# A change to a kernel

A Trainium2 kernel in raw Bass. Each change is traced through the code before it is run; then its result is given, and at the end why.

## The inputs

From the reference program:

~~~python
kernel_name = 'mk_gnn_resnorm_d2_gnn_r8_2a0757'
~~~

The reference program's inputs, by name, type and shape:

~~~text
x: float32 [12500, 128]
src: int32 [200000]
dst: int32 [200000]
edge_attr_128: float32 [200000, 128]
L0_gnn_W_l: float32 [128, 128]
L0_gnn_W_r: float32 [128, 128]
L0_gnn_att: float32 [4, 32]
L0_gnn_bias: float32 [128]
L0_gnn_ln_gamma: float32 [128]
L0_gnn_ln_beta: float32 [128]
L1_gnn_W1: float32 [128, 128]
L1_gnn_b1: float32 [128]
L1_gnn_W2: float32 [128, 128]
L1_gnn_b2: float32 [128]
~~~

## The kernel

This version passes the check below. Parts that the changes do not touch are left out, as marked.

~~~python
from contextlib import ExitStack
import concourse.bass as bass
from concourse import mybir
F32 = mybir.dt.float32
I32 = mybir.dt.int32
ALU = mybir.AluOpType
ACT = mybir.ActivationFunctionType
AX = mybir.AxisListType
P = 128
D = 128
H = 4
C = D // H
T = 8
G = P * T
U = 4
UP = 10
R = 5
HC = C + 1
WC = H * HC + H
NA = 56
DW = D + H
BIG = 2.0 ** 112
GAT_SLOPE, MLP_SLOPE, EPS = 0.2, 0.01, 1e-5
SOFT_LINKS = 8
# ... lines 25 to 30 stand in the diff
    def __add__(self, n):
        return Group(self.j, self.c + n, self.u)
    def times(self, a, b=0):
        return a * self.c + b if self.j is None else self.j * (self.u * a) + (a * self.c + b)
    def use(self, a, b, ring=U):
        at = a * (self.c // ring) + b
        return at if self.j is None else self.j * (a * (self.u // ring)) + at
    def at_least(self, n):
        return self.j is not None or self.c >= n
def node_loop(eng, pairs, stages):
    def steps(j, numbers):
        for c in numbers:
            for stage, lag in stages:
                if j is not None or 0 <= c - lag < pairs:
                    stage(Group(j, c - lag, UP))
    steps(None, range(UP))
    with eng.Fori(0, pairs // UP - 1) as j:
        steps(j, range(UP, 2 * UP))
    steps(None, range(pairs, pairs + max(lag for _, lag in stages)))
def sweep(eng, groups, step, ends=None, layer=0, back=1):
    def part(tag, j, first, steps, lo, n):
        regs = []
        if ends is not None:
            regs = [eng.alloc_register(f"ends{layer}_{tag}_{k}") for k in range(2 * n)]
            eng.load(regs, ends[0:1, bass.ds(2 * first if j is None else j * (2 * U), 2 * n)])
# ... lines 56 to 67 left out
def wait_alone(eng, waits, sem, value):
    eng.wait_ge(sem, value)
    eng.sem_inc(waits, 1)
class Chain:
# ... lines 72 to 78 left out
    def link(self, ins):
        self.mark(ins)
        self.eng.wait_ge(self.sem, self.base + self.n)
def build(nc, a, out, edges, groups, blocks):
    nodes = blocks * P
    pairs = blocks // 2
    assert groups % U == 0 and groups > U and pairs % UP == 0 and pairs > UP
    assert edges % T == 0 and 0 < groups * G - edges < G
    ctx = ExitStack()
    with ctx:
        def sb(name, shape, dt=F32):
            return ctx.enter_context(nc.sbuf_tensor(name, shape, dt))
        def pb(name, shape):
            return ctx.enter_context(nc.psum_tensor(name, shape, F32))
        xl_table = nc.dram_tensor("xl_table", (nodes, DW), F32, kind="Internal").ap()
# ... lines 94 to 101 left out
        w_lr = sb("w_lr", [P, 2 * D + H])
        w1, w2 = sb("w1", [P, D]), sb("w2", [P, D])
        att = sb("att", [P, D])
        att_col = sb("att_col", [P, 1])
        att_heads = sb("att_heads", [P, NA])
# ... lines 107 to 112 stand in the diff
        first_f = sb("first_f", [1, groups])
        ones = sb("ones", [1, P])
        spans = sb("spans", [1, 2 * groups], I32)
        xr = sb("xr", [P, blocks + 1, D])
        sums = sb("sums", [P, blocks, WC])
        e_self = sb("e_self", [P, blocks, H])
        src_idx = [sb(f"src_idx{s}", [P, T], I32) for s in range(U)]
        rows = [sb(f"rows{s}", [P, T, DW]) for s in range(U)]
        dst_near = [sb(f"dst_near{s}", [P, T + 2], I32) for s in range(U)]
        dst_row = [sb(f"dst_row{s}", [P, G + T], I32) for s in range(U)]
        xr_win = [sb(f"xr_win{s}", [P, D]) for s in range(U)]
        xr_more = sb("xr_more", [P, D])
        node_of = [sb(f"node_of{s}", [P, G]) for s in range(2)]
        edge_of = [sb(f"edge_of{s}", [P, T, P]) for s in range(2)]
        relu_h = [sb(f"relu_h{s}", [P, T, D]) for s in range(2)]
        prod = sb("prod", [P, T, D])
        wmsg = [sb(f"wmsg{s}", [P, T, WC]) for s in range(2)]
        win = sb("win", [P, WC])
# ... lines 131 to 150 left out
        lr_bank = [t[:, :, :].rearrange("p t d -> p (t d)").rearrange("p (b k) -> p b k", b=2) for t in ph]
        firsts_bank = pA[0][:, 0:groups]
        pool_waits, pe_waits, v_waits, sp_waits, act_waits = (
            nc.alloc_semaphore(n) for n in ("pool_waits", "pe_waits", "v_waits", "sp_waits", "act_waits"))
        sems = {}
        def S(name):
# ... lines 157 to 166 stand in the diff
        x1_pair = x1_table.rearrange("(q b p) d -> q p b d", b=2, p=P)
        out_pair = out.rearrange("(q b p) d -> q p b d", b=2, p=P)
        xr_pairs = xr_table[0:nodes, :].rearrange("(q b p) d -> q p b d", b=2, p=P)
        sums_blocks = sums_table[0:nodes, :].rearrange("(j b p) k -> j p b k", b=2 * UP, p=P)
        def slots(t, width=D):
            flat = t[:, 0:G].bitcast(F32) if t in dst_row else \
                t[:, :, :].rearrange("p t d -> p (t d)") if len(t.shape) == 3 else t[:, :]
            return [flat[:, k:k + 2 * width].rearrange("p (b d) -> p b d", b=2)
                    for k in range(0, G - 2 * width + 1, 2 * width)]
# ... lines 176 to 178 left out
        ring_w = (slots(edge_of[0], DW) + slots(edge_of[1], DW))[0:R]
        ring_c = (slots(node_of[0]) + slots(node_of[1]))[0:R]
        ring_d = (slots(dst_row[0]) + slots(dst_row[1]))[0:R]
# ... lines 182 to 184 left out
        xr_pair, e_self_pair, sums_pair = split(xr[:, 0:blocks, :]), split(e_self), split(sums)
        def heads_of(t):
            return t.rearrange("p b (h c) -> p b h c", h=H)
        def two(t):
            return t[:, :].unsqueeze(1).to_broadcast([P, 2, D])
# ... lines 190 to 216 stand in the diff
                pool.wait_ge(S("ident0"), 1)
                pool.affine_select(out=ident[:, :], in_=ident[:, :], compare_op=ALU.not_equal, fill=1.0,
                                   base=0, pattern=[[-1, P]], channel_multiplier=1).then_inc(S("ident_ready"), 1)
# ... lines 220 to 235 stand in the diff
                        pe.wait_ge(S("xT_ready"), q.times(1, -1))
                    for b in range(2):
                        ins = pe.transpose((pT1, pT2)[q.c % 2][:, b * P:(b + 1) * P], ring_x[q.c % (2 * R)][:, b, :],
                                           ident[:, :])
                    ins.then_inc(S("x_taken"), 1)
# ... lines 241 to 249 stand in the diff
                                        start=True, stop=True)
                    ins.then_inc(S("lr_ready"), 1)
                node_loop(pe, pairs, [(across, 0), (product, 1)])
                pe.wait_ge(S("first_ready"), 1)
# ... lines 254 to 259 stand in the diff
                    act.wait_ge(S("x_taken"), q.times(1, 1))
# ... lines 261 to 279 stand in the diff
                def link(ins):
                    nonlocal done
# ... lines 282 to 288 stand in the diff
                v.memset(carry_b[:, :], -BIG)
                v.wait_ge(S("iota_ready"), 2)
                v.tensor_copy(node_row[:, :], iota_i[:, :])
                link(v.tensor_copy(node_id[:, :], ids_i[:, :]))
                link(v.tensor_scalar(first_row[:, :], node_row[0:1, :], 0.0, None, ALU.is_equal))
                v.wait_ge(S("ends_in"), 32)
                pair_of = [t[:, :].rearrange("o (g k) -> o g k", k=2) for t in (ends_i, spans)]
                link(v.tensor_copy(spans[:, :], ends_i[:, :]))
                v.memset(ones[:, :], 1.0)
# ... lines 298 to 339 stand in the diff
            sp.dma_start(dst_row[s][:, 0:G + 2], bass.AP(a["dst"].tensor, g.times(G), [[0, P], [1, G + 2]]))\
              .then_inc(S(f"row_in0{s}"), 16)
        with nc.Block() as block:
            @block.sync
            def _(sp):
                base, n, n_more = (sp.alloc_register(r) for r in ("sp_base", "sp_n", "sp_n_more"))
                sp.reg_mov(n_more, 0)
                def window(first):
                    rows_at = sp.snap(first, min_val=0, max_val=nodes - 1)
                    return bass.AP(xr_table.tensor, rows_at * D, [[D, P], [1, D]])
                def step(g, near):
                    if g.j is None and g.c >= groups:
# ... lines 352 to 356 left out
                    sp.reg_mov(base, span[0])
                    def further():
                        sp.reg_add(base, base, P)
                        sp.reg_add(n_more, n_more, 1)
                        wait_alone(sp, sp_waits, S("xr_more_used"), sp.snap(n_more, min_val=1, max_val=1 << 20))
                        sp.dma_start(xr_more[:, :], window(base)).then_inc(S("xr_more_in"), 16)
                    further_windows(sp, n, span, further)
                sweep(sp, groups, step, spans)
            @block.gpsimd
            def _(pool):
                with pool.Fori(0, groups // U) as j:
                    for s in range(U):
                        wait_alone(pool, pool_waits, S(f"src_in0{s}"), j * 16 + 16)
                        for t in range(T):
                            pool.indirect_dma_start(rows[s][:, t, :], None, xl_table[:, :],
                                                    bass.IndirectOffsetOnAxis(ap=src_idx[s][:, t:t + 1], axis=0))\
                                .then_inc(S(f"gathered0{s}"), 16)
            @block.tensor
            def _(pe):
# ... lines 376 to 380 left out
                pe.sem_inc(S("xr_more_used"), 1)
                pe.sem_inc(S("node_more_used"), 1)
                pe.sem_inc(S("edge_more_used"), 1)
                def sources(g):
                    s, h = g.c % U, ph[g.c % 2]
                    wait_alone(pe, pe_waits, S(f"gathered0{s}"), g.use(16 * T, 16 * T))
                    if g.at_least(2):
# ... lines 388 to 391 left out
                def targets(g, span):
# ... lines 393 to 397 left out
                    def further():
# ... lines 399 to 404 left out
                        pe.sem_inc(S("node_more_used"), 1)
                    further_windows(pe, n, span, further)
                    pe.wait_ge(S(f"xr_in{s}"), g.use(16, 16))
# ... lines 408 to 410 left out
                def attend(g):
                    if g.at_least(1):
                        pe.wait_ge(S("shifted_ready"), g.times(1, 0))
                    out_t = logit_all.rearrange("p (h t) -> p t h", t=T)
                    for t in range(T):
                        if t % 4 == 0:
                            pe.wait_ge(S("relu_ready"), g.times(2, 1 + t // 4))
                        pe.matmul(out_t[:, t, :], relu_h[0][:, t, :], att_heads[:, :], start=(t == 0), stop=False)
                    linear = rows[g.c % U][:, :, D:DW].rearrange("p t h -> p h t")
                    pe.matmul(by_head(logit), ident[:, :], linear, start=False, stop=True).then_inc(S("logit_ready"), 1)
                def sum_up(g, span):
# ... lines 422 to 428 left out
                    def further():
# ... lines 430 to 434 left out
                        pe.sem_inc(S("summed"), 1)
# ... lines 436 to 440 left out
                def pick_last(g):
                    wait_alone(pe, pe_waits, S("win_ready"), count(n_win))
                    pe.matmul(pick, last_node[:, g.c % U:g.c % U + 1], win[:, :], start=True, stop=True)\
# ... lines 444 to 446 left out
                pe.matmul(pA[1][:, 256:512], ident[:, :], w_lr[:, 0:256], start=True, stop=True)
                def step(g, near):
                    more = not (g.j is None and g.c >= groups)
                    beyond = not (g.j is None and g.c + 1 >= groups)
                    if not g.at_least(1):
# ... lines 452 to 467 left out
                    if g.at_least(1):
# ... lines 469 to 471 left out
                    if g.at_least(1):
# ... lines 473 to 475 left out
            def _(act):
# ... lines 477 to 480 left out
                zeros = bass.AP(sums_table.tensor, 0, [[WC, P], [P * WC, blocks + 1], [1, WC]])
                act.dma_start(zeros, win[:, :].unsqueeze(1).to_broadcast([P, blocks + 1, WC]))\
                   .then_inc(S("win_out"), 16)
                def relu(g):
                    for half, k in enumerate(range(0, T, 4)):
                        h = ph[g.c % 2][:, k:k + 4, :]
                        act.wait_ge(S("h_ready"), g.times(2, half + 1))
                        act.activation(relu_h[0][:, k:k + 4, :], h, ACT.Relu, scale=1.0 - GAT_SLOPE)\
                           .then_inc(S("relu_ready"), 1)
                def keep(span):
                    def visit(k):
# ... lines 492 to 495 left out
                        act.activation(win[:, :], pA[k][:, 0:WC], ACT.Copy).then_inc(S("win_ready"), 1)
                        act.wait_ge(S("win_ready"), count(n_win))
                        at = act.snap(node, min_val=0, max_val=nodes - 1)
                        act.dma_start(bass.AP(sums_table.tensor, at * WC, [[WC, P], [1, WC]]), win[:, :])\
# ... lines 500 to 506 left out
                def step(g, near):
                    if not g.at_least(1):
                        relu(g)
                    if not (g.j is None and g.c + 1 >= groups):
                        relu(g + 1)
                    if g.at_least(1):
                        keep(near(g + -1))
                    if not (g.j is None and g.c >= groups):
# ... lines 515 to 522 left out
            def _(v):
# ... lines 524 to 528 left out
                for s in range(U):
                    v.sem_inc(S(f"rows_free0{s}"), 1)
                v.sem_inc(S("dst_taken0"), U)
                soft, hide = Chain(v, S("soft_chain")), Chain(v, S("hide_chain"))
                def node_one_hot(g):
                    s = g.c % U
                    first, ids = first_node[:, s:s + 1], dst_row[s][:, 1:1 + G]
                    v.wait_ge(S(f"row_in0{s}"), g.use(16, 16))
                    hide.at(g.times(HIDE_LINKS))
                    hide.link(v.tensor_tensor(first, node_id[:, 0:1], dst_row[s][:, 1:2], ALU.add))
                    if g.at_least(2):
# ... lines 540 to 542 left out
                def further_one_hots(g, span):
                    s = g.c % U
                    first, ids = first_node[:, s:s + 1], dst_row[s][:, 1:1 + G]
                    def further():
                        v.reg_add(n_hide, n_hide, 1)
                        wait_alone(v, v_waits, S("node_more_used"), count(n_hide))
                        v.tensor_scalar(first, first, float(P), None, ALU.add).then_inc(S("more_chain"), 1)
# ... lines 550 to 554 left out
                    v.tensor_tensor(last_node[:, s:s + 1], first, dst_row[s][:, G:G + 1], ALU.is_equal)
                def prepare(g):
                    s = g.c % U
                    soft.at(g.times(SOFT_LINKS))
                    v.wait_ge(S(f"near_in0{s}"), g.use(16, 16))
                    soft.link(v.tensor_scalar(dst_big[:, :], dst_near[s][:, :], BIG, None, ALU.mult))
                    v.tensor_tensor(by_head(step_pen)[:, :, 1:T], dst_big[:, 1:T].unsqueeze(1).to_broadcast([P, H, T - 1]),
                                    dst_big[:, 2:T + 1].unsqueeze(1).to_broadcast([P, H, T - 1]), ALU.subtract)
                    v.tensor_scalar(pen_first[:, :], dst_big[:, 1:T + 1], dst_big[:, 0:1], -1.0,
                                    ALU.subtract, ALU.mult)
                    v.tensor_scalar(pen_last[:, :], dst_big[:, 1:T + 1], dst_big[:, T + 1:T + 2], None, ALU.subtract)
                    v.tensor_tensor(is_last[:, :], dst_big[:, 1:T + 1], dst_big[:, 2:T + 2], ALU.not_equal)
                    ahead = dst_row[s][0:H, 0:G].rearrange("h (p e) -> h e p", e=T)[:, 0:2, :]
                    behind = dst_row[s][0:H, T:G + T].rearrange("h (p e) -> h e p", e=T)[:, 0:2, :]
                    soft.link(v.tensor_tensor(row_pen[:, :, :], ahead, behind, ALU.subtract))
                    soft.link(v.tensor_scalar(row_pen[:, :, :], row_pen[:, :, :], BIG, None, ALU.mult))
                    assert soft.n == PREPARE_LINKS
                def maxima(g):
                    soft.at(g.times(SOFT_LINKS), PREPARE_LINKS)
                    v.wait_ge(S("logit_ready"), g.times(1, 1))
                    soft.link(v.tensor_tensor_scan(fwd[:, :], step_pen[:, 0:H * T], logit, -BIG,
                                                   ALU.add, ALU.max))
                    v.tensor_tensor_scan(run[:, ::-1], step_pen[:, :0:-1], fwd[:, ::-1], -BIG,
                                         ALU.add, ALU.max).then_inc(S("run_ready"), 1)
                def weigh(g):
# ... lines 580 to 582 left out
                    v.tensor_tensor(heads[:, :, :, 0:C], rows[s][:, :, 0:D].rearrange("p t (h c) -> p t h c", h=H),
                                    heads[:, :, :, C:HC].to_broadcast([P, T, H, C]), ALU.mult)\
                     .then_inc(S(f"rows_free0{s}"), 1)
                    if g.at_least(1):
                        v.wait_ge(S("picked"), g.times(1, 0))
                        by = lambda t: t[0:1, 0:H * HC].rearrange("o (h k) -> o h k", k=HC)
                        v.tensor_tensor(by(carried), by(pick), r_exp[0:1, :].unsqueeze(2).to_broadcast([1, H, HC]),
                                        ALU.mult)
                def across(g):
                    v.wait_ge(S("ends_across"), g.times(1, 1))
                    soft.link(v.tensor_copy(carry_f[:, 0:1], carry_f[:, P:P + 1]))
                    v.tensor_tensor_scan(carry_f[:, 1:P + 1], row_pen[:, 0, :], pT1[0:H, 0:P], carry_f[:, 0:1],
                                         ALU.add, ALU.max)
                    v.tensor_tensor_scan(carry_b[:, P - 1::-1], row_pen[:, 1, ::-1], pT1[0:H, 2 * P - 1:P - 1:-1],
                                         -BIG, ALU.add, ALU.max).then_inc(S("carry_ready"), 1)
                def edge_one_hot(g, span):
# ... lines 599 to 605 left out
                    def further():
                        v.reg_add(n_sum, n_sum, 1)
                        wait_alone(v, v_waits, S("edge_more_used"), count(n_sum))
                        v.tensor_scalar(dst_rel[:, :], dst_rel[:, :], -float(P), None, ALU.add)\
# ... lines 610 to 615 left out
                def shift(g):
                    w = wmsg[g.c % 2]
                    v.wait_ge(S("carry_back"), g.times(1, 1))
                    v.tensor_tensor(from_f[:, :, :], pT2[:, 0:H].unsqueeze(2).to_broadcast([P, H, T]),
                                    pen_first[:, :].unsqueeze(1).to_broadcast([P, H, T]), ALU.add)
                    soft.link(v.tensor_tensor(from_b[:, :, :], pT2[:, H:2 * H].unsqueeze(2).to_broadcast([P, H, T]),
                                              pen_last[:, :].unsqueeze(1).to_broadcast([P, H, T]), ALU.add))
                    soft.link(v.tensor_tensor(top[:, :, :], from_f[:, :, :], by_head(run), ALU.max))
                    soft.link(v.tensor_tensor(top[:, :, :], top[:, :, :], from_b[:, :, :], ALU.max))
                    v.tensor_tensor(w[:, :, H * HC:WC], top[:, :, :].rearrange("p h t -> p t h"),
                                    is_last[:, :].unsqueeze(2).to_broadcast([P, T, H]), ALU.mult)
# ... lines 627 to 631 left out
                def step(g, near):
                    last = g + -1
                    more = not (g.j is None and g.c >= groups)
                    if not g.at_least(1):
# ... lines 636 to 641 left out
                    if not (g.j is None and g.c + 1 >= groups):
                        further_one_hots(g + 1, near(g + 1))
                    if g.at_least(1):
# ... lines 645 to 647 left out
                    if g.at_least(1):
# ... lines 649 to 651 left out
                    if not (g.j is None and g.c + 2 >= groups):
                        node_one_hot(g + 2)
                    if not (g.j is None and g.c + 1 >= groups):
                        prepare(g + 1)
                sweep(v, groups, step, spans)
        end_phase()
        stat = [sb(f"stat{s}", [P, 2, 12]) for s in range(R)]
        def layer_norm(tag, bank, result):
# ... lines 660 to 668 left out
            def root(act, q):
                s = stat[q.c % R]
                act.wait_ge(S(f"{tag}_var"), q.times(1, 1))
                act.activation(s[:, :, 8], s[:, :, 7], ACT.Sqrt, bias=eps[:, 0:1]).then_inc(S(f"{tag}_std"), 1)
            def invert(v, q):
# ... lines 674 to 677 left out
                v.scalar_tensor_tensor(s[:, :, 10], s[:, :, 6], -1.0, s[:, :, 9], ALU.mult, ALU.mult)\
                 .then_inc(S(f"{tag}_offset"), 1)
            def scale(act, q):
                s = stat[q.c % R]
                act.wait_ge(S(f"{tag}_offset"), q.times(1, 1))
                for b in range(2):
                    ins = act.activation(result(q)[:, b, :], bank(q)[:, b * D:(b + 1) * D], ACT.Identity,
                                         bias=s[:, b, 10:11], scale=s[:, b, 9:10])
                ins.then_inc(S(f"{tag}_normed"), 1)
            return stats, root, invert, scale
        node_m = relu_h[0][:, :, :].rearrange("p t d -> p (t d)")[:, 0:blocks * H].rearrange("p (b h) -> p b h", h=H)
        to_exp = prod[:, :, :].rearrange("p t d -> p (t d)")[:, 0:2 * blocks * H]\
            .rearrange("p (k b h) -> p k b h", k=2, h=H)
        xl_ring, agg_ring, self_ring, norm_ring, x1_ring = ring_a, ring_b, ring_c, ring_d, ring_e
        with nc.Block() as block:
# ... lines 693 to 697 left out
            def _(sp):
                for k in range(pairs // UP):
                    sp.dma_start(sums[:, 2 * UP * k:2 * UP * (k + 1), :], sums_blocks[k]).then_inc(S("sums_in"), 16)
                def load(q):
                    s, s2 = q.c % R, q.c % (2 * R)
                    if q.at_least(2 * R):
                        sp.wait_ge(S("out_added"), q.times(1, 1 - 2 * R))
                    sp.dma_start(ring_x[s2], x_pair[q.times(1)]).then_inc(S(f"x_again{s2}"), 16)
                    if q.at_least(R):
                        sp.wait_ge(S("self_made"), q.times(1, 1 - R))
                    sp.dma_start(xl_ring[s], xl_again[q.times(1)]).then_inc(S(f"xl_again{s}"), 16)
                node_loop(sp, pairs, [(load, 0)])
            @block.gpsimd
            def _(pool):
                pool.memset(xr[:, :, :], 0.0)
                pool.wait_ge(S("merged"), 1)
                def from_self(q):
                    s = q.c % R
                    pool.wait_ge(S(f"xl_again{s}"), q.use(16, 16, R))
                    if q.at_least(R):
                        pool.wait_ge(S("all_added"), q.times(1, 1 - R))
                    pool.tensor_tensor(heads_of(self_ring[s]), heads_of(xl_ring[s]),
                                       e_self_pair[:, q.times(1)].unsqueeze(3).to_broadcast([P, 2, H, C]), ALU.mult)\
                        .then_inc(S("self_made"), 1)
                def by_gamma(q):
                    pool.wait_ge(S("na_normed"), q.times(1, 1))
                    pool.tensor_tensor(norm_ring[q.c % R], norm_ring[q.c % R], two(gamma), ALU.mult)\
                        .then_inc(S("gamma_made"), 1)
                node_loop(pool, pairs, [(from_self, 0), (by_gamma, 2)])
            @block.tensor
            def _(pe):
# ... lines 729 to 732 left out
                def combine(q):
                    s, s2 = q.c % R, q.c % (2 * R)
                    pe.wait_ge(S(f"x_again{s2}"), q.use(16, 16, 2 * R))
                    pe.wait_ge(S("self_made"), q.times(1, 1))
                    pe.wait_ge(S("agg_made"), q.times(1, 1))
                    if q.at_least(2):
                        pe.wait_ge(S("na_normed"), q.times(1, -1))
                    add_up((pT1, pT2)[q.c % 2], [ring_x[s2], two(bias), agg_ring[s], self_ring[s]])\
                        .then_inc(S("all_added"), 1)
                def residual(q):
                    pe.wait_ge(S("gamma_made"), q.times(1, 1))
                    if q.at_least(2):
                        pe.wait_ge(S("nb_normed"), q.times(1, -1))
                    add_up(pA[q.c % 2], [ring_x[q.c % (2 * R)], two(beta), norm_ring[q.c % R]])\
                        .then_inc(S("out_added"), 1)
                node_loop(pe, pairs, [(combine, 0), (residual, 3)])
            @block.scalar
            def _(act):
                act.wait_ge(S("merge_in"), 1)
                act.activation(to_exp, to_exp, ACT.Exp).then_inc(S("merge_exp"), 1)
                def scale_first(q):
                    if q.at_least(R):
                        act.wait_ge(S("out_added"), q.times(1, 1 - R))
                    scale_a(act, q)
                def finish(q):
                    s = q.c % R
                    if q.at_least(R):
                        act.wait_ge(S(f"x1_out{s}"), q.use(16, 0, R))
# ... lines 761 to 763 left out
                node_loop(act, pairs, [(scale_first, 2), (lambda q: root_a(act, q), 1),
                                       (finish, 5), (lambda q: root_b(act, q), 4)])
                for s in range(R):
                    act.wait_ge(S(f"x1_out{s}"), 16 * (pairs // R))
            @block.vector
            def _(v):
                n = 0
                def link(ins):
                    nonlocal n
                    n += 1
                    ins.then_inc(S("merge_chain"), 1)
                    v.wait_ge(S("merge_chain"), n)
                den = sums[:, :, 0:H * HC].rearrange("p b (h k) -> p b h k", k=HC)[:, :, :, C]
                peak = sums[:, :, H * HC:WC]
                v.wait_ge(S("sums_in"), 16 * (pairs // UP))
                link(v.tensor_scalar(node_m, den, 0.0, -BIG, ALU.is_le, ALU.mult))
                link(v.tensor_tensor(peak, peak, node_m, ALU.add))
                link(v.tensor_tensor(node_m, peak, e_self[:, :, :], ALU.max))
# ... lines 782 to 784 left out
                link(v.tensor_tensor(node_m, den, to_exp[:, 0], ALU.mult))
                link(v.tensor_tensor(node_m, node_m, to_exp[:, 1], ALU.add))
                link(v.reciprocal(node_m, node_m))
                v.tensor_tensor(peak, to_exp[:, 0], node_m, ALU.mult)
                v.tensor_tensor(e_self[:, :, :], to_exp[:, 1], node_m, ALU.mult).then_inc(S("merged"), 1)
                v.wait_ge(S("merged"), 1)
                def aggregate(q):
# ... lines 792 to 794 left out
                    if q.at_least(R):
                        v.wait_ge(S("all_added"), q.times(1, 1 - R))
                    v.tensor_tensor(heads_of(agg_ring[q.c % R]), num, scale, ALU.mult).then_inc(S("agg_made"), 1)
# ... lines 798 to 803 left out
                node_loop(v, pairs, [(aggregate, 0), (lambda q: invert_a(v, q), 2), (stats_first, 1),
                                     (lambda q: invert_b(v, q), 5), (stats_second, 4)])
        end_phase()
# ... lines 807 to 813 left out
        attr = [dst_row[s][:, 0:G].bitcast(F32).rearrange("p (t d) -> p t d", t=T) for s in range(U)]
        banks = [t[:, 0:P] for t in (pA[0], pA[1], pT1, pT2)]
        more_bank, row_bank = ph[0][:, 0, :], ph[1][:, 0, :]
        with nc.Block() as block:
            @block.sync
            def _(sp):
                sp.dma_start(dst_all, bass.AP(a["dst"].tensor, 1, [[T, P], [G, groups], [1, T]])).then_inc(S("dsts_in"), 16)
                def load(g, parts=P):
                    s = g.c % U
                    sp.wait_ge(S("neigh_summed"), g.times(1, 1))
                    sp.dma_start(src_idx[s][:, :], bass.AP(a["src"].tensor, g.times(G), [[T, P], [1, T]]))\
                      .then_inc(S(f"src_in1{s}"), 16)
                    src = bass.AP(a["edge_attr"].tensor, g.times(G * D), [[T * D, parts], [1, T * D]])
                    sp.dma_start(attr[s][0:parts].rearrange("p t d -> p (t d)"), src).then_inc(S(f"attr_in{s}"), 16)
                with sp.Fori(0, groups // U - 1) as j:
                    for s in range(U):
                        load(Group(j, s))
                for n in range(groups - U, groups):
                    load(Group(None, n), min(P, -(-(edges - n * G) // T)))
            @block.gpsimd
            def _(pool):
                with pool.Fori(0, groups // U) as j:
                    for s in range(U):
                        wait_alone(pool, pool_waits, S(f"src_in1{s}"), j * 16 + 16)
                        for t in range(T):
                            pool.indirect_dma_start(rows[s][:, t, 0:D], None, x1_table[:, :],
                                                    bass.IndirectOffsetOnAxis(ap=src_idx[s][:, t:t + 1], axis=0))\
                                .then_inc(S(f"gathered1{s}"), 16)
            @block.tensor
            def _(pe):
                n, n_sum = pe.alloc_register("pe1_n"), pe.alloc_register("pe1_n_sum")
                pe.reg_mov(n_sum, 0)
                pe.sem_inc(S("neigh_summed"), U)
# ... lines 847 to 852 left out
                def step(g, near):
                    if g.j is None and g.c >= groups:
# ... lines 855 to 860 left out
                    wait_alone(pe, pe_waits, S(f"attr_in{s}"), g.use(16, 16))
                    wait_alone(pe, pe_waits, S(f"gathered1{s}"), g.use(16 * T, 16 * T))
# ... lines 863 to 868 left out
            def _(v):
# ... lines 870 to 872 left out
                v.sem_inc(S("added"), U)
# ... lines 874 to 878 left out
                def nodes_from(first):
                    return neigh_t[:, bass.ds(v.snap(first, min_val=0, max_val=nodes - 1), P)]
                def one_hot(of, rel):
                    return v.tensor_tensor(of, rel.unsqueeze(2).to_broadcast([P, T, P]),
                                           row_bank.unsqueeze(1).to_broadcast([P, T, P]), ALU.is_equal)
                def mark(g, span):
                    s = g.c % U
                    rel = rel_all[:, bass.ds(g.times(1), 1), :].rearrange("p g t -> p (g t)")
                    def further():
                        v.reg_add(n_sum, n_sum, 1)
                        v.reg_add(at, at, P)
                        v.tensor_scalar(rel_more, rel_more, -float(P), None, ALU.add).then_inc(S("rel_more"), 1)
# ... lines 891 to 893 left out
                        v.tensor_tensor(nodes_from(at), nodes_from(at), more_bank, ALU.add).then_inc(S("more_added"), 1)
# ... lines 895 to 901 left out
                def add(g, span):
                    v.wait_ge(S("neigh_summed"), g.times(1, U + 1))
                    v.tensor_tensor(nodes_from(span[0]), nodes_from(span[0]), banks[g.c % U], ALU.add)\
                     .then_inc(S("added"), 1)
                    v.wait_ge(S("added"), g.times(1, U + 1))
                def step(g, near):
                    if not (g.j is None and g.c >= groups):
                        mark(g, near(g))
                    if g.at_least(LAG):
                        add(g + -LAG, near(g + -LAG))
                sweep(v, groups, step, spans, 1, LAG)
        end_phase()
        h_ring, hT_ring, out_ring = ring_a, ring_c, ring_d
# ... lines 915 to 918 left out
        with nc.Block() as block:
# ... lines 920 to 922 left out
            def _(sp):
                def load(q):
                    s = q.c % (2 * R)
                    if q.at_least(2 * R):
                        sp.wait_ge(S("mlp_ready"), q.times(1, 1 - 2 * R))
                    sp.dma_start(ring_x[s], x1_pair[q.times(1)]).then_inc(S(f"x1_in{s}"), 16)
                node_loop(sp, pairs, [(load, 0)])
            @block.tensor
            def _(pe):
                def across(q):
                    s2 = q.c % (2 * R)
                    pe.wait_ge(S(f"x1_in{s2}"), q.use(16, 16, 2 * R))
                    if q.at_least(1):
# ... lines 936 to 939 left out
                def up(q):
                    pe.wait_ge(S("hT_made"), q.times(1, 1))
                    if q.at_least(2):
                        pe.wait_ge(S("z_ready"), q.times(1, -1))
                    pe.matmul((pT1, pT2)[q.c % 2][:, 0:2 * P], w1[:, :], hT_ring[q.c % R].rearrange("p b n -> p (b n)"),
# ... lines 945 to 958 left out
            def _(act):
                def add_b1(q):
# ... lines 961 to 963 left out
                    act.activation(h_ring[q.c % R], (pT1, pT2)[q.c % 2][:, 0:2 * P].rearrange("p (b n) -> p b n", b=2),
                                   ACT.Identity, bias=b1[:, 0:1]).then_inc(S("z_ready"), 1)
                def finish(q):
                    s = q.c % R
                    if q.at_least(R):
                        act.wait_ge(S(f"out{s}"), q.use(16, 0, R))
# ... lines 970 to 973 left out
                for s in range(R):
                    act.wait_ge(S(f"out{s}"), 16 * (pairs // R))
            @block.vector
            def _(v):
                def h_in(q):
# ... lines 979 to 981 left out
                    v.scalar_tensor_tensor(hT_ring[q.c % R], across_bank.rearrange("p (b n) -> p b n", b=2), 2.0,
                                           neigh_pair[:, q.times(1)], ALU.mult, ALU.add).then_inc(S("hT_made"), 1)
                def leaky(q):
                    v.wait_ge(S("z_ready"), q.times(1, 1))
                    v.scalar_tensor_tensor(h_ring[q.c % R], h_ring[q.c % R], MLP_SLOPE, h_ring[q.c % R],
                                           ALU.mult, ALU.max).then_inc(S("act_made"), 1)
# ... lines 988 to 991 left out
def kernel(**inputs):
# ... lines 993 to 996 left out
    src, dst = np.asarray(inputs["src"]), np.asarray(inputs["dst"])
    n, edges = x.shape[0], src.shape[0]
    blocks = -(-(n + 1) // (2 * UP * P)) * 2 * UP
    groups = -(-edges // (U * G)) * U
# ... lines 1001 to 1009 left out
    for name, of in (("W_l", "L0_gnn_W_l"), ("W_r", "L0_gnn_W_r"), ("bias", "L0_gnn_bias"), ("gamma", "L0_gnn_ln_gamma"),
                     ("beta", "L0_gnn_ln_beta"), ("W1", "L1_gnn_W1"), ("b1", "L1_gnn_b1"), ("W2", "L1_gnn_W2"),
                     ("b2", "L1_gnn_b2")):
# ... lines 1013 to 1020 left out
~~~

## The check

Each version is built for the chip and then run in the instruction-level simulator with its race detector on. The run must end, and the outputs must be finite and agree with the reference within bounds. A version can fail by a data race, a semaphore race, a deadlock, NaN or inf, wrong values, a read of memory that it has not written, or a refusal by the build. The simulator fills memory that was never written with NaN and refuses most reads of bytes that still belong to an earlier tile. The race detector takes semaphore waits and drains, with what follows from them, as order. Queue order serves between TensorE's matmuls and transposes, except in the row-tile case below; on another engine it does not order a compute instruction's write after an earlier compute instruction's read, whatever the distance. It also counts as data races, when nothing orders them, two engines on one PSUM bank and 32-partition quadrant, reads included; two matmuls from different row tiles of one tiling mode into one bank and quadrant; and two Pool instructions in which different Q7 cores both read or both write the same 16 partitions, the cores being counted from each operand's start partition. A wait on an engine's compute instruction covers its earlier compute instructions. Most reads of SBUF or PSUM bytes last written under another tensor's name are refused, padding included.

## Change 1, to the kernel above

~~~diff
--- before.py
+++ after.py
@@ -25,6 +25,7 @@
 PREPARE_LINKS = 3
 HIDE_LINKS = 1
 LAG = 3
+AHEAD = U - 1
 class Group:
     def __init__(self, j, c, u=U):
         self.j, self.c, self.u = j, c, u
@@ -107,6 +108,7 @@
         first_row = sb("first_row", [1, P])
         bias, gamma, beta, b2 = (sb(n, [P, D]) for n in ("bias", "gamma", "beta", "b2"))
         b1 = sb("b1", [P, 1])
+        one = sb("one", [P, 1])
         eps = sb("eps", [P, 1])
         ends_i = sb("ends_i", [1, 2 * groups], I32)
         firsts = sb("firsts", [P, groups])
@@ -157,10 +159,12 @@
             if name not in sems:
                 sems[name] = nc.alloc_semaphore(name)
             return sems[name]
-        def end_phase():
-            nc.clear_and_free_semaphores(list(sems.values()))
+        def end_phase(*kept):
+            ending = [n for n in sems if n not in kept]
+            nc.clear_and_free_semaphores([sems[n] for n in ending])
             nc.all_engine_barrier()
-            sems.clear()
+            for n in ending:
+                del sems[n]
         x_pair = a["x"].rearrange("(q b p) d -> q p b d", b=2, p=P)
         xl_pair = xl_table.rearrange("(q b p) d -> q p b d", b=2, p=P)
         xl_again = xl_table[:, 0:D].rearrange("(q b p) d -> q p b d", b=2, p=P)
@@ -190,27 +194,26 @@
         with nc.Block() as block:
             @block.sync
             def _(sp):
-                for t, n in ((w_lr[:, 0:D], "W_l"), (w_lr[:, DW:DW + D], "W_r"), (w1[:, :], "W1"), (w2[:, :], "W2")):
-                    sp.dma_start(t, a[n]).then_inc(S("consts_in"), 16)
-                sp.dma_start(att_col[:, :], a["att"].rearrange("(p o) -> p o", o=1)).then_inc(S("consts_in"), 16)
-                for t, n in ((att, "att"), (bias, "bias"), (gamma, "gamma"), (beta, "beta"), (b2, "b2")):
-                    sp.dma_start(t[:, :], a[n].partition_broadcast(P)).then_inc(S("consts_in"), 16)
-                sp.dma_start(b1[:, :], a["b1"].rearrange("(p o) -> p o", o=1)).then_inc(S("consts_in"), 16)
-                ends = a["dst"][1:1 + groups * G].rearrange("(o g e) -> o g e", o=1, e=G)
-                end_of = ends_i[:, :].rearrange("o (g k) -> o g k", k=2)
-                with nc.allow_non_contiguous_dma(reason="one number of each group"):
-                    sp.dma_start(end_of[:, :, 0:1], ends[:, :, 0:1]).then_inc(S("ends_in"), 16)
-                    sp.dma_start(end_of[:, :, 1:2], ends[:, :, G - 1:G]).then_inc(S("ends_in"), 16)
+                for t, n in ((w_lr[:, 0:D], "W_l"), (w_lr[:, DW:DW + D], "W_r")):
+                    sp.dma_start(t, a[n]).then_inc(S("products_in"), 16)
                 def load(q):
                     if q.at_least(2 * R):
                         sp.wait_ge(S("x_taken"), q.times(1, 1 - 2 * R))
                     s = q.c % (2 * R)
                     sp.dma_start(ring_x[s], x_pair[q.times(1)]).then_inc(S(f"x_in{s}"), 16)
                 def store(q):
+                    s = q.c % R
+                    sp.wait_ge(S("xl_ready"), q.times(1, 1))
+                    sp.dma_start(xl_pair[q.times(1)], ring_w[s]).then_inc(S(f"xl_out{s}"), 16)
                     sp.wait_ge(S("xr_ready"), q.times(1, 1))
                     sp.dma_start(xr_pairs[q.times(1)], xr_pair[:, q.times(1)]).then_inc(S("xr_out"), 16)
-                node_loop(sp, pairs, [(load, 0), (store, 8)])
+                node_loop(sp, pairs, [(load, 0), (store, 7)])
+                for g in range(AHEAD):
+                    sp.dma_start(src_idx[g][:, :], bass.AP(a["src"].tensor, g * G, [[T, P], [1, T]]))\
+                      .then_inc(S(f"src_in0{g}"), 16)
                 sp.wait_ge(S("xr_out"), 16 * pairs)
+                for s in range(R):
+                    sp.wait_ge(S(f"xl_out{s}"), 16 * (pairs // R))
             @block.gpsimd
             def _(pool):
                 pool.memset(ident[:, :], 0.0).then_inc(S("ident0"), 1)
@@ -220,16 +223,14 @@
                 pool.iota(iota_i[:, :], pattern=[[1, P]], base=0, channel_multiplier=0).then_inc(S("iota_ready"), 1)
                 pool.iota(ids_i[:, :], pattern=[[P, blocks]], base=0, channel_multiplier=1)\
                     .then_inc(S("iota_ready"), 1)
-                pool.wait_ge(S("consts_in"), 176)
-                def weigh_self(q):
-                    pool.wait_ge(S("self_ready"), q.times(1, 1))
-                    l_self = ring_d[q.c % R]
-                    pool.tensor_tensor(l_self, l_self, two(att), ALU.mult).then_inc(S("self_weighed"), 1)
-                node_loop(pool, pairs, [(weigh_self, 0)])
+                def add_linear(q):
+                    pool.wait_ge(S("self_summed"), q.times(1, 1))
+                    e_of = e_self_pair[:, q.times(1)]
+                    pool.tensor_tensor(e_of, e_of, ring_w[q.c % R][:, :, D:DW], ALU.add).then_inc(S("e_made"), 1)
+                node_loop(pool, pairs, [(add_linear, 0)])
             @block.tensor
             def _(pe):
                 pe.wait_ge(S("ident_ready"), 1)
-                pe.wait_ge(S("consts_in"), 176)
                 def across(q):
                     pe.wait_ge(S(f"x_in{q.c % (2 * R)}"), q.use(16, 16, 2 * R))
                     if q.at_least(2):
@@ -241,9 +242,10 @@
                 def product(q):
                     pe.wait_ge(S("xT_ready"), q.times(1, 1))
                     if not q.at_least(1):
+                        pe.wait_ge(S("products_in"), 32)
                         pe.wait_ge(S("linear_ready"), 1)
                     if q.at_least(2):
-                        pe.wait_ge(S("xl_ready"), q.times(1, -1))
+                        pe.wait_ge(S("xr_ready"), q.times(1, -1))
                         pe.wait_ge(S("self_added"), q.times(1, -1))
                     for b in range(2):
                         ins = pe.matmul(lr_bank[q.c % 2][:, b, 0:DW + D], ring_a[q.c % R][:, b, :], w_lr[:, :],
@@ -254,6 +256,15 @@
                 pe.matmul(firsts_bank, ones[:, :], first_f[:, :], start=True, stop=True).then_inc(S("first_spread"), 1)
             @block.scalar
             def _(act):
+                act.dma_start(att[:, :], a["att"].partition_broadcast(P)).then_inc(S("att_in"), 16)
+                act.dma_start(att_col[:, :], a["att"].rearrange("(p o) -> p o", o=1)).then_inc(S("att_in"), 16)
+                act.wait_ge(S("eps_made"), 1)
+                act.activation(one[:, :], eps[:, :], ACT.Copy).then_inc(S("act_ready"), 1)
+                ends = a["dst"][1:1 + groups * G].rearrange("(o g e) -> o g e", o=1, e=G)
+                end_of = ends_i[:, :].rearrange("o (g k) -> o g k", k=2)
+                with nc.allow_non_contiguous_dma(reason="one number of each group"):
+                    act.dma_start(end_of[:, :, 0:1], ends[:, :, 0:1]).then_inc(S("ends_in"), 16)
+                    act.dma_start(end_of[:, :, 1:2], ends[:, :, G - 1:G]).then_inc(S("ends_in"), 16)
                 act.wait_ge(S("zeros_ready"), 1)
                 act.dma_start(xr_table[nodes:nodes + P, :], win[:, 0:D]).then_inc(S("pad_out"), 16)
                 def copy_xT(q):
@@ -261,19 +272,24 @@
                     pT = (pT1, pT2)[q.c % 2]
                     act.activation(ring_a[q.c % R], pT[:, 0:2 * P].rearrange("p (b n) -> p b n", b=2), ACT.Copy)\
                        .then_inc(S("xT_ready"), 1)
-                def copy_xl(q):
+                def copy_out(q):
                     s = q.c % R
                     act.wait_ge(S("lr_ready"), q.times(1, 1))
                     if q.at_least(R):
                         act.wait_ge(S(f"xl_out{s}"), q.use(16, 0, R))
                         act.wait_ge(S("e_made"), q.times(1, 1 - R))
                     act.activation(ring_w[s], lr_bank[q.c % 2][:, :, 0:DW], ACT.Copy).then_inc(S("xl_ready"), 1)
-                    act.wait_ge(S("xl_ready"), q.times(1, 1))
-                    act.dma_start(xl_pair[q.times(1)], ring_w[s]).then_inc(S(f"xl_out{s}"), 16)
-                node_loop(act, pairs, [(copy_xT, 0), (copy_xl, 1)])
+                    act.activation(xr_pair[:, q.times(1)], lr_bank[q.c % 2][:, :, DW:DW + D], ACT.Copy)\
+                       .then_inc(S("xr_ready"), 1)
+                node_loop(act, pairs, [(copy_xT, 0), (copy_out, 1)])
+                for t, n in ((bias, "bias"), (gamma, "gamma"), (beta, "beta"), (b2, "b2")):
+                    act.dma_start(t[:, :], a[n].partition_broadcast(P)).then_inc(S("late_in"), 16)
+                for t, n in ((w1, "W1"), (w2, "W2")):
+                    act.dma_start(t[:, :], a[n]).then_inc(S("late_in"), 16)
+                act.dma_start(b1[:, :], a["b1"].rearrange("(p o) -> p o", o=1)).then_inc(S("late_in"), 16)
+                act.wait_ge(S("act_ready"), 1)
                 act.wait_ge(S("pad_out"), 16)
-                for s in range(R):
-                    act.wait_ge(S(f"xl_out{s}"), 16 * (pairs // R))
+                act.wait_ge(S("late_in"), 112)
             @block.vector
             def _(v):
                 done = 0
@@ -282,7 +298,16 @@
                     done += 1
                     ins.then_inc(S("node_chain"), 1)
                     v.wait_ge(S("node_chain"), done)
-                v.memset(eps[:, :], EPS)
+                v.memset(eps[:, :], EPS).then_inc(S("eps_made"), 1)
+                v.memset(win[:, :], 0.0).then_inc(S("zeros_ready"), 1)
+                v.wait_ge(S("att_in"), 32)
+                v.wait_ge(S("products_in"), 32)
+                att_part = relu_h[0][:, 0, :]
+                link(v.tensor_tensor(att_part, w_lr[:, 0:D], att[:, :], ALU.mult))
+                link(v.tensor_reduce(w_lr[:, D:DW], att_part.rearrange("p (h c) -> p h c", h=H), AX.X, ALU.add))
+                link(v.tensor_scalar(w_lr[:, D:DW], w_lr[:, D:DW], GAT_SLOPE, None, ALU.mult))
+                v.sem_inc(S("linear_ready"), 1)
+                link(v.tensor_scalar(att[:, :], att[:, :], 1.0 - GAT_SLOPE, None, ALU.mult))
                 v.memset(step_pen[:, :], -BIG)
                 v.memset(carried[:, :], 0.0)
                 v.memset(carry_f[:, :], -BIG)
@@ -298,42 +323,33 @@
                 v.tensor_copy(first_f[:, :], pair_of[0][:, :, 0]).then_inc(S("first_ready"), 1)
                 link(v.tensor_tensor(pair_of[1][:, :, 1], pair_of[0][:, :, 1], pair_of[0][:, :, 0], ALU.subtract))
                 link(v.tensor_scalar(pair_of[1][:, :, 1], pair_of[1][:, :, 1], 7, None, ALU.arith_shift_right))
-                v.wait_ge(S("consts_in"), 176)
-                link(v.tensor_tensor(win[:, 0:D], w_lr[:, 0:D], att[:, :], ALU.mult))
-                link(v.tensor_reduce(w_lr[:, D:DW], win[:, 0:D].rearrange("p (h c) -> p h c", h=H), AX.X, ALU.add))
-                link(v.tensor_scalar(w_lr[:, D:DW], w_lr[:, D:DW], GAT_SLOPE, None, ALU.mult))
-                v.memset(win[:, :], 0.0).then_inc(S("zeros_ready"), 1)
-                v.sem_inc(S("linear_ready"), 1)
                 link(v.memset(att_heads[:, :], 0.0))
                 for h in range(H):
                     link(v.tensor_copy(att_heads[C * h:C * (h + 1), h:h + 1], att_col[C * h:C * (h + 1), :]))
                 def hidden_self(q):
                     n = q.times(1, 1)
                     h_self = ring_d[q.c % R]
-                    v.wait_ge(S("xl_ready"), n)
-                    if q.at_least(R):
-                        v.wait_ge(S("e_made"), q.times(1, 1 - R))
+                    v.wait_ge(S("xr_ready"), n)
                     r = lr_bank[q.c % 2][:, :, DW:DW + D]
-                    v.tensor_copy(xr_pair[:, q.times(1)], r).then_inc(S("xr_ready"), 1)
                     v.tensor_tensor(h_self, ring_w[q.c % R][:, :, 0:D], r, ALU.add).then_inc(S("self_added"), 1)
                     v.wait_ge(S("self_added"), n)
-                    v.tensor_scalar(h_self, h_self, 0.0, 1.0 - GAT_SLOPE, ALU.max, ALU.mult)\
-                     .then_inc(S("self_ready"), 1)
+                    v.scalar_tensor_tensor(h_self, h_self, 0.0, two(att), ALU.max, ALU.mult).then_inc(S("self_weighed"), 1)
                 def sum_self(q):
                     v.wait_ge(S("self_weighed"), q.times(1, 1))
-                    e_of = e_self_pair[:, q.times(1)]
-                    v.tensor_reduce(e_of, heads_of(ring_d[q.c % R]), AX.X, ALU.add).then_inc(S("self_summed"), 1)
-                    v.wait_ge(S("self_summed"), q.times(1, 1))
-                    v.tensor_tensor(e_of, e_of, ring_w[q.c % R][:, :, D:DW], ALU.add).then_inc(S("e_made"), 1)
-                node_loop(v, pairs, [(hidden_self, 0), (sum_self, 2)])
+                    v.tensor_reduce(e_self_pair[:, q.times(1)], heads_of(ring_d[q.c % R]), AX.X, ALU.add)\
+                     .then_inc(S("self_summed"), 1)
+                node_loop(v, pairs, [(hidden_self, 0), (sum_self, 1)])
+                v.wait_ge(S("e_made"), pairs)
                 v.wait_ge(S("first_spread"), 1)
                 v.tensor_copy(firsts[:, :], firsts_bank)
-        end_phase()
+        end_phase(*[f"src_in0{g}" for g in range(AHEAD)])
         def load_group(sp, g):
             s = g.c % U
-            sp.wait_ge(S(f"rows_free0{s}"), g.use(1, 1))
-            sp.dma_start(src_idx[s][:, :], bass.AP(a["src"].tensor, g.times(G), [[T, P], [1, T]]))\
-              .then_inc(S(f"src_in0{s}"), 16)
+            if not (g.j is None and g.c + AHEAD >= groups):
+                later, s3 = g + AHEAD, (g.c + AHEAD) % U
+                sp.wait_ge(S(f"rows_free0{s3}"), later.use(1, 1))
+                sp.dma_start(src_idx[s3][:, :], bass.AP(a["src"].tensor, later.times(G), [[T, P], [1, T]]))\
+                  .then_inc(S(f"src_in0{s3}"), 16)
             sp.wait_ge(S("dst_taken0"), g.times(1, 1))
             sp.dma_start(dst_near[s][:, :], bass.AP(a["dst"].tensor, g.times(G), [[T, P], [1, T + 2]]))\
               .then_inc(S(f"near_in0{s}"), 16)
~~~

### Trace

Step 1, the diff in order.
- `AHEAD = U - 1` = 3.
- New `one` [P,1].
- `end_phase(*kept)` leaves named semaphores uncleared.
- sync, node phase: loads only `w_lr` under `products_in`; stores xl and xr at lag 7; then loads `src_idx[0..2]` and waits for the table stores.
- gpsimd: `add_linear` replaces `weigh_self`.
- tensor: `consts_in` waits replaced by `products_in`; `xl_ready` guard becomes `xr_ready`.
- scalar: loads att, ends and late constants; a one-column activation; `copy_out` copies xl and xr.
- vector: `linear_ready` chain moved earlier with scratch in `relu_h[0]`; att scaled; one `scalar_tensor_tensor` per pair.
- `load_group`: the source load now belongs to group g+3, ahead of the destination loads of g.

Step 2, constants. `products_in` gets two DMAs, 32, and both waits ask for 32. `att_in` gets two and the wait is 32. `late_in` gets 4+2+1 = 7, which is 112, as waited. `one` is written by Copy from `eps` after `eps_made`, with SBUF operands. Vector scales `att` after the link behind its first read. `sem_inc(linear_ready)` follows a link wait, so `w_lr[:, D:DW]` has landed. These counts agree.

Step 3, may PE overwrite `lr_bank` too early? product(2) waits `xr_ready` >= 1 and `self_added` >= 1. ACT increments `xr_ready` after both copies of pair 0, and DVE's only remaining read of that bank precedes `self_added`. DVE also waits `xr_ready` before reading, so ACT and DVE do not meet there. `q.times(1, -1)` for q=12 gives 11, covering pair 10. Closed.

Step 4, ring reuse after the removed `e_made` wait in `hidden_self`. For q=5, ring_d[0] was read by sum_self(0). DVE waits `xr_ready` >= 6. ACT issued that copy after `e_made` >= 1, and Pool made `e_made` after `self_summed` >= 1, so the read is finished. The chain also covers ring_w[0]: hidden_self(0) read it before sum_self(0), the xl store is held by `xl_out0` >= 16, and the Pool read is the one counted by `e_made`.

Step 5, can the store lag lock the node phase? copy_out(5) waits for store(0), issued at sync step 7. load(7) has no wait since 7 < 10. In the middle, copy_out(15) needs store(10) at step 17, and load(17) waits `x_taken` >= 8, already met. The tail drains all stores. No cycle.

Step 6, `att_part = relu_h[0][:, 0, :]`. Does ring_a overlap it while ACT writes xT(0)? The definition of ring_a is left out, so this stays undecided and is not counted.

Step 7, kept semaphores. `src_in00..02` each hold 16 from the preload, and Pool's `j * 16 + 16` at j=0 asks for 16. Slot 3 gets its first increment from load_group(0): later.c = 3, wait `rows_free03` >= 3//4 + 1 = 1, supplied by `v.sem_inc(S(f"rows_free0{s}"), 1)`. Group 0 therefore loads its dst buffers. The accounting is sound for group 0.

Step 8, load_group(1). `later = g + AHEAD` has c = 4, s3 = 0. `sp.wait_ge(S("rows_free00"), later.use(1, 1))` asks 4//4 + 1 = 2. The initial count is 1. The other printed increment is on the multiply of the rows in `weigh(0)`. This wait stands before `dst_near[1]` and `dst_row[1]` are loaded on the same queue. In the old version load_group(1) asked `rows_free01` >= 1, met at once, and group 4 was the first to ask for 2. Question: can weigh(0) finish without group 1's destinations?

Step 9, vector side. `node_one_hot(g)` waits `row_in0{s}` >= 16 for group 1. Step 0 of the sweep prints `further_one_hots(g + 1, near(g + 1))`, which uses group 1's first_node and ids; the later `node_one_hot(g + 2)` creates only groups 2 and up. Group 1's one-hot must thus be made before that line, in the unprinted opening of step 0 or before the sweep. The end of step 0 also has `prepare(g + 1)`, waiting `near_in01` >= 16. The call of weigh itself is unprinted, so an independent route is wanted.

Step 10, scalar side. In step 0 ACT runs relu(0), then `relu(g + 1)` = relu(1), and only after that the omitted block for group g. relu(1) waits `h_ready` >= g.times(2, 1) = 3, which needs group 1's h from PE. h(1) includes `targets(1)`, whose one-hot comes from `dst_row[1]`. weigh(0) multiplies rows by `heads[..., C:HC]`, the softmax weights that follow shift(0). The exponent needs ACT, and its place in ACT's queue after relu(1) is the natural reading of the omitted block. The matching PE step also prepares group g+1 ahead, as `beyond` tests g.c + 1.

Step 11, the cycle: sync waits for weigh(0) before dst(1); DVE waits for dst(1) in node_one_hot(1), and ACT waits for h(1) in relu(1); both stand before weigh(0). `soft.at` fits this: prepare(1) is issued in step 0, while the `last = g + -1` blocks under `g.at_least(1)` begin in step 1. Could weigh(0) sit in the six omitted lines 636–641? Those must hold the one-hots of groups 0 and 1, prepare(0) and the start of group 0's maxima. shift(0) must wait for `carry_back` from PE as well, so it hardly fits.

Step 12, does something else release it? `dst_taken0` starts at 4 and is not the blocker. No DMA or second increment raises `rows_free00` in printed lines. The cycle does not depend on timing: a source ring of 4 run 3 ahead ties dst(g) to weigh(g-1), while DVE asks for dst(g+2) within step g.

Step 13, weighing. The node phase closes on its printed waits, apart from the unseen ring_a aliasing. The second phase should stop on every schedule at load_group(1), with `rows_free00` stuck at 1 against a wait for 2. The forecast is a deadlock; the remaining doubt is the omitted placement of weigh.

Verdict before the run: it deadlocks (chance of passing: 8 in 100).

### Result

The version deadlocked.

~~~text
DeadlockException: Deadlock detected!
simulate(): machine quiescent with 22 timeline(s) still parked — deadlock:
  core 0 I-1652: parked on SemWait { wait: SyncWait { sync_type: semaphore, id: 125, ant_name: Some("src_in00"), wait_mode: sem_ge_reg, wait_value: None, wait_reg: Some("Pool_tmp_1649") }, receive_overhead_ns: 8 }
  core 0 I-1846: parked on SemWait { wait: SyncWait { sync_type: semaphore, id: 139, ant_name: Some("run_ready"), wait_mode: sem_ge_imm, wait_value: Some(1), wait_reg: None }, receive_overhead_ns: 29 }
  core 0 I-2757: parked on SemWait { wait: SyncWait { sync_type: semaphore, id: 136, ant_name: Some("h_ready"), wait_mode: sem_ge_imm, wait_value: Some(3), wait_reg: None }, receive_overhead_ns: 8 }
  core 0 I-3298: parked on SemWait { wait: SyncWait { sync_type: semaphore, id: 115, ant_name: Some("row_in01"), wait_mode: sem_ge_imm, wait_value: Some(16), wait_reg: None }, receive_overhead_ns: 7 }
[cut]
~~~

## Trying a fix

Steps 8 to 11 found this: Vector's `row_in01` >= 16, `h_ready` >= 3 and `run_ready` >= 1 all trace back to unloaded destinations of group 1; Pool lacks `src_in00`. Since `node_one_hot(g + 2)` is asked in step g, the source load must trail the windows with `AHEAD` 2. The printed message is cut.

~~~diff
--- before.py
+++ after.py
@@ -26,5 +26,5 @@
 HIDE_LINKS = 1
 LAG = 3
-AHEAD = U - 1
+AHEAD = U - 2
 class Group:
     def __init__(self, j, c, u=U):
@@ -344,6 +344,5 @@
                 v.tensor_copy(firsts[:, :], firsts_bank)
         end_phase(*[f"src_in0{g}" for g in range(AHEAD)])
-        def load_group(sp, g):
-            s = g.c % U
+        def load_sources(sp, g):
             if not (g.j is None and g.c + AHEAD >= groups):
                 later, s3 = g + AHEAD, (g.c + AHEAD) % U
@@ -351,4 +350,6 @@
                 sp.dma_start(src_idx[s3][:, :], bass.AP(a["src"].tensor, later.times(G), [[T, P], [1, T]]))\
                   .then_inc(S(f"src_in0{s3}"), 16)
+        def load_group(sp, g):
+            s = g.c % U
             sp.wait_ge(S("dst_taken0"), g.times(1, 1))
             sp.dma_start(dst_near[s][:, :], bass.AP(a["dst"].tensor, g.times(G), [[T, P], [1, T + 2]]))\
@@ -378,4 +379,5 @@
                         sp.dma_start(xr_more[:, :], window(base)).then_inc(S("xr_more_in"), 16)
                     further_windows(sp, n, span, further)
+                    load_sources(sp, g)
                 sweep(sp, groups, step, spans)
             @block.gpsimd
~~~

Destinations and windows of group 1 now precede the wait for `weigh(0)`, and those of group 2 follow it, which suits a `weigh(0)` that likely sits in Vector step 1 before `node_one_hot(3)`. Slots 0 and 1 are preloaded, slots 2 and 3 ask `rows_free0` for 1, so counts hold. The left-out place of `weigh`, and a race in the node phase or over the kept semaphores that the deadlock hid, remain the risks. Chance of passing: 80 in 100.

The patched version passed the check.

The pass confirms that the cycle is gone; the patched version was not run on a chip. The patch cures the fault. It gives up one group of source lead, with the third preload, and puts each source load behind the current group's destinations and windows. The calls of `load_group` and `weigh` stand in left-out lines, so the orders given for them are read from the printed lines around them. The forecast's "those of group 2 follow it" is false: source 4 is requested in step 2, after group 2's destinations. "must trail the windows with `AHEAD` 2" is too strong: `AHEAD` 1 also fits, and trailing the windows was not tested alone.

## Why change 1 failed

Waits on in-order queues that form a cycle never end. The rule comes from the code's order; a chip would hang too, and the Trainium skill on debugging hangs names unsatisfiable semaphore waits as a cause. Before the change, `load_group(g)` waited for the release by `weigh(g - 4)`, so the destinations of groups 0 to 3 needed only the initial counts. The change made `load_group(g)` wait for `weigh(g - 1)` before it loaded the destinations of group g, so those of group 1 stood behind `weigh(0)`, which could not run without them.

The trace in hindsight. The forecast was right. Step 8 decided it, and steps 9 to 11 closed the cycle; these hold.

Steps 9 to 11 leaned on left-out lines for the place of `weigh(0)` and of group 1's one-hot. The message settles the second, with the value that step 10 computed for `h_ready`. Group 0's maxima had not run either, which fits a `weigh(0)` that had not run.

Step 6 left the overlap of `ring_a` with `relu_h[0]` open. The patched version keeps those lines and passed, so the check finds no fault there.

To carry over. When a prefetch of a later group moves onto a queue ahead of the current group's loads, compute the first trip whose slot wait needs a real release, and check that the releasing work does not itself need a load queued behind that wait.
